# Mean of gathered item embeddings per user, projected with bias

A Trainium2 kernel in raw Bass, and a series of changes to it. Each change is traced through the code, then its result is given.

For each of eight tiles of 128 users, VectorE sorts the ids, GpSimd gathers the first 26 table rows of every user by indirect DMA, and TensorE (diagonal matmuls into `turned`) and VectorE (into `sums`) add them. Up to 14 further ids per user are placed on spare partitions, gathered into `rest_rows` and added by a matmul; a branch handles whatever remains. The mean is transposed, split into high and low float32r parts and multiplied with weight blocks of 500 columns (NB = 25), split the same way into five slots of `w_hi` and `w_lo`. A unit is one (load, tile) product; a tile joins the stream of loads at `JOIN[t]` and catches up on up to four earlier loads, while ScalarE or VectorE moves each PSUM bank to `stage` and SP stores it. Every engine runs its own program, and counted semaphores alone order the engines.

## The inputs

The reference program's inputs, by name, type and shape:

~~~text
r_sequence_ids: int32 [1024, 200]
L0_rec_emb_table: float32 [12500, 512]
L0_rec_proj_w: float32 [512, 12500]
L0_rec_proj_b: float32 [12500]
~~~

## The kernel

This version passes the check below.

~~~python
import concourse.bass as bass
from concourse import mybir
from contextlib import ExitStack
def mean_embedding_projection(nc, ids, table, proj, bias, out, FAST=26,
                              JOIN=(0, 10, 14, 17, 20, 22, 24, 26)):
    F32, F32R, BF16 = mybir.dt.float32, mybir.dt.float32r, mybir.dt.bfloat16
    I32, U32 = mybir.dt.int32, mybir.dt.uint32
    ALU, ACT, AX = mybir.AluOpType, mybir.ActivationFunctionType, mybir.AxisListType
    P = 128
    USERS, SEQ = ids.shape
    ITEMS, HID = table.shape
    TILES = USERS // P
    K = HID // P
    TOP = 8
    BW = 500
    NB = ITEMS // BW
    BACK = 1
    TURNS = TOP // BACK
    ROUNDS = 5
    SORTED = ROUNDS * TOP
    REST = SORTED - FAST
    REST_AT = 14
    LISTED = -(-FAST // TOP) * TOP
    RAW, SPLIT, BIAS, ROWS, PLACED, BANKS = 2, 5, 4, 12, 2, 6
    CH = 2
    ON_PE, DIAGS = ((0, FAST), (18, FAST), (24, FAST)), 4
    RAW_MORE, MORE_LOADS = 2, 16
    ACT_TILES, BOTH_TILES = 1, 5
    PART_AT = (0, 32, 64)
    BIAS_ROWS = PART_AT[-1] + NB
    COLS = FAST * TILES
    GROUP, STAGE = 1, 11
    AGAIN = LISTED - FAST
    MORE = -(-(SEQ - FAST) // TOP)
    KEY_OPS = 4
    SORT_OPS = KEY_OPS + 2 * ROUNDS
    SORT_NEXT, SELECT_NEXT = (1, 5, 9, 13, 17), 19
    TURN_AHEAD, MEAN_AHEAD, REST_AHEAD, SUM_AHEAD = 1, 3, 3, 3
    RAW_AT = TILES * (SEQ + -(-(SEQ - FAST) // TOP))
    VALUES, PLACE, TOTALS, BEFORE = P, P + REST, 2 * P, 2 * P + 2 * TILES
    assert NB * BW == ITEMS and FAST % CH == 0 and ROWS % CH == 0 and STAGE * GROUP * BW >= TILES * SEQ
    assert len(SORT_NEXT) == ROUNDS and PLACE < TOTALS
    assert NB <= PART_AT[1] and BIAS_ROWS <= P
    start = [max(0, q - (SPLIT - 1)) if t else 0 for t, q in enumerate(JOIN)]
    LOADS = start[-1] + NB
    steps = []
    for q in range(LOADS):
        for t in range(1, TILES):
            if JOIN[t] == q:
                steps += [(x, t, 1) for x in range(start[t], q)]
        here = [t for t in range(TILES) if JOIN[t] <= q < start[t] + NB]
        steps.append((q, here[0], len(here)))
    units = [(q, first + m) for q, first, n in steps for m in range(n)]
    UNITS = len(units)
    assert UNITS == TILES * NB
    first_unit = [min(r for r, (x, _) in enumerate(units) if x == q) for q in range(LOADS)]
    last_unit = [max(r for r, (x, _) in enumerate(units) if x == q) for q in range(LOADS)]
    joined = [min(r for r, (_, x) in enumerate(units) if x == t) for t in range(TILES)]
    stores, at = [], 0
    for q, first, n in steps:
        for m in range(0, n, GROUP):
            stores.append((at + m, q, first + m, min(GROUP, n - m)))
        at += n
    by_act = [r < joined[ACT_TILES] or r < joined[BOTH_TILES] and r % 2 == 0 for r in range(UNITS)]
    nth_moved = [sum(by_act[x] == by_act[r] for x in range(r)) for r in range(UNITS)]
    late = sorted({units[r][0] for r in range(UNITS) if not by_act[r]})
    late_first = [min(r for r, (x, _) in enumerate(units) if x == q and not by_act[r]) for q in late]
    late_last = [max(r for r, (x, _) in enumerate(units) if x == q and not by_act[r]) for q in late]
    pe_columns = [range(*ON_PE[t]) if t < len(ON_PE) else range(0) for t in range(TILES)]
    by_pe = [j in pe_columns[t] for t in range(TILES) for j in range(FAST)]
    nth = [sum(by_pe[x] == by_pe[c] for x in range(c)) for c in range(COLS)]
    dve_last = [max((c for c in range(FAST * t, FAST * (t + 1)) if not by_pe[c]), default=None) for t in range(TILES)]
    assert all(at % CH == 0 for pair in ON_PE for at in pair)
    GATHER_LEAD = 5
    def column_due(c):
        t, j = divmod(c, FAST)
        if by_pe[c]:
            return joined[t] - 2
        begin, end = joined[t - 1] - 2 if t > 1 else 0, joined[t] - SUM_AHEAD
        return begin + (end - begin) * j // (dve_last[t] - FAST * t)
    ONCE = RAW + RAW_MORE
    raw_slot = [q if q <= ONCE else (q - 1) % ONCE if q < MORE_LOADS else q % RAW for q in range(LOADS)]
    raw_turn = [sum(raw_slot[x] == raw_slot[q] for x in range(q + 1)) for q in range(LOADS)]
    raw_last = [max((x for x in range(q) if raw_slot[x] == raw_slot[q]), default=None) for q in range(LOADS)]
    assert MORE_LOADS < JOIN[TILES // 2] and RAW_AT + BW <= (STAGE - K) * BW
    split_due = [None] * SPLIT + [min(last_unit[q - SPLIT] + 1, first_unit[q] - 1) for q in range(SPLIT, LOADS)]
    w_view = proj.rearrange("(k p) n -> p k n", p=P)
    out_view = out.rearrange("(m p) n -> p m n", p=P)
    ids_view = ids.rearrange("(m p) s -> p m s", p=P)
    bias_view = bias.rearrange("(b n) -> b n", n=BW)
    ctx = ExitStack()
    with ctx:
        def sb(name, shape, dt):
            return ctx.enter_context(nc.sbuf_tensor(name, shape, dt))
        def sem(name):
            return ctx.enter_context(nc.semaphore(name))
        ids_sb = sb("ids_sb", [P, TILES, SEQ], I32)
        shift = sb("shift", [P, SEQ], F32)
        key = sb("key", [P, SEQ], F32)
        top = sb("top", [P, TILES, SORTED], F32)
        index = sb("index", [P, TILES, SORTED], U32)
        count = sb("count", [P, TILES], F32)
        count1 = sb("count1", [P, TILES], F32)
        inv_count = sb("inv_count", [P, TILES], F32)
        limit = sb("limit", [P, MORE], I32)
        ones = sb("ones", [P, 1], F32)
        zero = sb("zero", [P, 1], F32)
        hit = sb("hit", [1, TILES, MORE], F32)
        rounds_f = sb("rounds_f", [1, 2 * TILES], F32)
        need = sb("need", [1, 2 * TILES], I32)
        many = sb("many", [P, 2 * TILES], BF16)
        fits = sb("fits", [P, TILES], F32)
        misses = sb("misses", [P, TILES], F32)
        rest = sb("rest", [P, TILES], BF16)
        before = sb("before", [P, TILES], F32)
        through = sb("through", [P, TILES], F32)
        ones_b = sb("ones_b", [P, P], BF16)
        earlier = sb("earlier", [P, P], BF16)
        slot_col = sb("slot_col", [P, 1], I32)
        slots = sb("slots", [P, P], F32)
        own_slot = sb("own_slot", [P, 1], F32)
        select = sb("select", [P, P], F32)
        mask = sb("mask", [P, TILES, FAST], F32)
        diag = sb("diag", [P, DIAGS, P], F32)
        bias_parts = sb("bias_parts", [BIAS_ROWS, BW], BF16)
        pick = sb("pick", [BIAS_ROWS, NB], BF16)
        placed = sb("placed", [P, PLACED, P], F32)
        rank = sb("rank", [P, 1], F32)
        chosen = sb("chosen", [P, REST], F32)
        value = sb("value", [P, 1], F32)
        rest_index = sb("rest_index", [P, TILES], U32)
        rest_rows = sb("rest_rows", [P, HID], F32)
        rest_mean = sb("rest_mean", [P, HID], F32)
        rows = sb("rows", [P, ROWS, HID], F32)
        mean = sb("mean", [P, HID], F32)
        ident = sb("ident", [P, P], F32)
        with ExitStack() as over_means:
            raw_more = []
            for part in ("hi", "lo"):
                over_means.enter_context(nc.sbuf_tensor(f"before_raw_{part}", [P, TILES // 2, K * P], F32))
                raw_more.append(over_means.enter_context(nc.sbuf_tensor(f"raw_at_{part}", [P, K, BW], F32)))
                over_means.enter_context(nc.sbuf_tensor(f"behind_raw_{part}", [P, TILES // 2 * K * P - K * BW], F32))
        mean_hi = sb("mean_hi", [P, TILES, K * P], F32R)
        mean_lo = sb("mean_lo", [P, TILES, K * P], F32R)
        fb_key = sb("fb_key", [P, SEQ + AGAIN], F32)
        fb_top = sb("fb_top", [P, TOP], F32)
        fb_index = sb("fb_index", [P, TOP], U32)
        fb_rows = sb("fb_rows", [P, BACK, HID], F32)
        w_raw = sb("w_raw", [P, RAW, K, BW], F32)
        with ExitStack() as over_halves:
            last_halves = []
            for part in ("hi", "lo"):
                over_halves.enter_context(nc.sbuf_tensor(f"before_diags_{part}", [P, SPLIT - 1, K, BW], F32))
                last_halves.append(over_halves.enter_context(nc.sbuf_tensor(f"diags_at_{part}", [P, K * BW], F32)))
        w_hi = sb("w_hi", [P, SPLIT, K, BW], F32R)
        w_lo = sb("w_lo", [P, SPLIT, K, BW], F32R)
        bias_sb = sb("bias_sb", [P, BIAS, BW], F32)
        stage = sb("stage", [P, STAGE, GROUP, BW], F32)
        slot_row = diag[:, 0].bitcast(I32)
        first_diags = [half[:, P * i:P * (i + 1)] for half in last_halves for i in range(K * BW // P)]
        start_area = stage[:].rearrange("p g m n -> p (g m n)")
        valid = start_area[:, 0:TILES * SEQ].rearrange("p (t s) -> p t s", t=TILES)
        over = start_area[:, TILES * SEQ:TILES * (SEQ + MORE)].rearrange("p (t r) -> p t r", t=TILES)
        raw_once = start_area[:, (STAGE - K) * BW:].rearrange("p (k n) -> p k n", k=K)
        bias_raw = start_area[0:BIAS_ROWS, RAW_AT:RAW_AT + BW]
        acc = ctx.enter_context(nc.psum_tensor("acc", [P, BANKS, 512], F32))
        turned = ctx.enter_context(nc.psum_tensor("turned", [P, K * P], F32))
        sums = ctx.enter_context(nc.psum_tensor("sums", [P, HID], F32))
        overs = sums[0:1]
        first_list = acc[:, BANKS - 1]
        s_ids0 = sem("first_ids_loaded")
        s_ids = sem("ids_loaded")
        s_const = sem("constants_set")
        s_ident = sem("identity_built")
        s_sort = sem("sort_steps")
        s_index = sem("index_ready")
        s_totals = sem("totals_summed")
        s_before = sem("places_summed")
        s_select = sem("select_steps")
        s_listed = sem("rests_listed")
        s_placed = sem("places_ready")
        s_slot = sem("slot_steps")
        s_rest_index = sem("rest_index_ready")
        s_rest_zeroed = sem("rest_rows_zeroed")
        s_rest_rows = sem("rest_rows_gathered")
        s_rest = sem("rests_summed")
        s_rest_mean = sem("rest_means_ready")
        s_count = sem("count_steps")
        s_overs = sem("overs_summed")
        s_need = sem("needs_ready")
        s_zeroed = sem("rows_zeroed")
        s_rows = [sem(f"rows_gathered{i}") for i in range(ROWS)]
        s_added = sem("columns_added_by_tensor")
        s_summed = sem("columns_summed")
        s_cleared = sem("sums_cleared")
        s_mean = sem("means_ready")
        s_turned = sem("means_turned")
        s_mean_hi = sem("mean_hi_ready")
        s_mean_lo = sem("mean_lo_ready")
        s_fb = [sem(f"branch_steps{t}") for t in range(TILES)]
        s_fb_go = sem("branch_index_ready")
        s_fb_rows = sem("branch_rows_gathered")
        s_pool_passed = sem("pool_passed")
        s_dve_passed = sem("dve_passed")
        s_raw = [sem(f"w_loaded{i}") for i in range(RAW + RAW_MORE + 1)]
        s_bias = [sem(f"bias_loaded{i}") for i in range(BIAS)]
        s_w_hi = sem("w_hi_ready")
        s_w_lo = sem("w_lo_ready")
        s_product = sem("products_done")
        s_moved_by_act = sem("banks_freed_by_act")
        s_moved_by_dve = sem("banks_freed_by_dve")
        s_masks = sem("masks_ready")
        s_diag = sem("diagonals_ready")
        s_bias_zero = sem("bias_rows_zeroed")
        s_bias_raw = sem("bias_rows_loaded")
        s_bias_hi = sem("bias_high_ready")
        s_bias_parts = sem("bias_split_steps")
        s_pick = sem("pick_steps")
        s_stored = [sem(f"stored{i}") for i in range(STAGE)]
        block = ctx.enter_context(nc.Block())
        def further(engine, t):
            return engine.value_load(need[0:1, t + TILES:t + TILES + 1], min_val=0, max_val=MORE)
        def further_before(engine, t):
            return engine.value_load(need[0:1, t:t + 1], min_val=0, max_val=MORE * TILES)
        def wait_moved(engine, r):
            engine.wait_ge(s_moved_by_act if by_act[r] else s_moved_by_dve, nth_moved[r] + 1)
        def wait_used(engine, c):
            engine.wait_ge(s_added if by_pe[c] else s_summed, nth[c] + 1)
        def raw(q):
            if raw_slot[q] == ONCE:
                return raw_once
            return w_raw[:, raw_slot[q]] if raw_slot[q] < RAW else raw_more[raw_slot[q] - RAW][:]
        def diagonal_of(c):
            return first_diags[c] if c < FAST else diag[:, nth[c] % DIAGS]
        def list_of(t):
            return turned if t else first_list
        @block.sync
        def _(sp):
            def load_w(q):
                if raw_last[q] is not None:
                    sp.wait_ge(s_w_lo, raw_last[q] + 1)
                sp.dma_start(raw(q), w_view[:, :, bass.ts(q % NB, BW)]).then_inc(s_raw[raw_slot[q]], 16)
            def load_bias(i):
                if i >= BIAS:
                    wait_moved(sp, late_last[i - BIAS])
                sp.dma_start(bias_sb[:, i % BIAS], bias_view[late[i] % NB:late[i] % NB + 1].to_broadcast([P, BW])).then_inc(
                    s_bias[i % BIAS], 16)
            def store(g):
                r, q, first, n = stores[g]
                wait_moved(sp, r + n - 1)
                sp.dma_start(out_view[:, first:first + n, bass.ts(q % NB, BW)],
                             stage[:, g % STAGE, 0:n]).then_inc(s_stored[g % STAGE], 16)
            sp.dma_start(ids_sb[:, 0], ids_view[:, 0]).then_inc(s_ids0, 16)
            sp.dma_start(ids_sb[:, 1:], ids_view[:, 1:]).then_inc(s_ids, 16)
            for q in range(RAW):
                load_w(q)
            sp.wait_ge(s_bias_zero, 1)
            for at in PART_AT:
                sp.dma_start(bias_raw[at:at + NB], bias_view).then_inc(s_bias_raw, 16)
            first_loads = [q for q in range(LOADS) if raw_last[q] is None or raw_last[q] < SPLIT]
            for q in first_loads[RAW:]:
                load_w(q)
                if q == ONCE:
                    for i in range(BIAS):
                        load_bias(i)
            sp.wait_ge(s_bias_parts, 3)
            for r in range(UNITS):
                for g in range(len(stores)):
                    if stores[g][0] + stores[g][3] - 1 == r:
                        store(g)
                for q in range(len(first_loads), LOADS):
                    if split_due[raw_last[q]] == r:
                        load_w(q)
                for i in range(BIAS, len(late)):
                    if r == late_last[i - BIAS]:
                        load_bias(i)
            for i in range(STAGE):
                sp.wait_ge(s_stored[i], 16 * len(range(i, len(stores), STAGE)))
        @block.gpsimd
        def _(pool):
            def alone():
                pool.sem_inc(s_pool_passed, 1)
            pool.memset(ident[:], 0.0).then_inc(s_ident, 1)
            pool.wait_ge(s_ident, 1)
            pool.affine_select(out=ident[:], in_=ident[:], compare_op=ALU.not_equal, fill=1.0, base=0,
                               pattern=[[-1, P]], channel_multiplier=1).then_inc(s_ident, 1)
            pool.iota(limit[:], pattern=[[TOP, MORE]], base=FAST, channel_multiplier=0).then_inc(s_ident, 1)
            pool.iota(slot_row, pattern=[[1, P]], base=0, channel_multiplier=0).then_inc(s_ident, 1)
            pool.iota(slot_col[:], pattern=[[1, 1]], base=0, channel_multiplier=1).then_inc(s_ident, 1)
            pool.memset(ones_b[:], 1.0).then_inc(s_ident, 1)
            pool.wait_ge(s_ident, 6)
            pool.affine_select(out=earlier[:], in_=ones_b[:], compare_op=ALU.is_ge, fill=0.0, base=-1,
                               pattern=[[1, P]], channel_multiplier=-1).then_inc(s_ident, 1)
            def gather(dst, column):
                return pool.indirect_dma_start(
                    out=dst, out_offset=None, in_=table,
                    in_offset=bass.IndirectOffsetOnAxis(ap=column, axis=0),
                    bounds_check=ITEMS - 1, oob_is_err=False)
            for t in range(TILES):
                for j in range(FAST):
                    c = FAST * t + j
                    if j == REST_AT:
                        pool.wait_ge(s_rest_index, t + 1)
                        if t:
                            pool.wait_ge(s_rest, t)
                        else:
                            pool.wait_ge(s_rest_zeroed, 1)
                        alone()
                        gather(rest_rows[:], rest_index[:, t:t + 1]).then_inc(s_rest_rows, 16)
                    if j % TOP == 0:
                        pool.wait_ge(s_index, ROUNDS * t + j // TOP + 1)
                    if c % CH == 0:
                        if c < ROWS:
                            pool.wait_ge(s_zeroed, c // CH + 1)
                        else:
                            wait_used(pool, c - ROWS + CH - 1)
                        if t > 1 and column_due(c) > GATHER_LEAD:
                            wait_moved(pool, column_due(c) - GATHER_LEAD - 1)
                        alone()
                    elif j % TOP == 0:
                        alone()
                    gather(rows[:, c % ROWS], index[:, t, j:j + 1]).then_inc(s_rows[c % ROWS], 16)
                pool.wait_ge(s_need, 1)
                rounds = further(pool, t)
                with pool.If(rounds > 0):
                    rounds_before = further_before(pool, t)
                    with pool.Fori(0, rounds) as r:
                        for turn in range(TURNS):
                            pool.wait_ge(s_fb_go, TURNS * (rounds_before + r) + (turn + 1))
                            alone()
                            for c in range(BACK):
                                gather(fb_rows[:, c], fb_index[:, BACK * turn + c:BACK * turn + c + 1]).then_inc(
                                    s_fb_rows, 16)
        @block.scalar
        def _(act):
            def clear(g):
                nc.scalar.activation(rows[:, CH * g:CH * (g + 1)].rearrange("p c d -> p (c d)"),
                                     zero[:, 0:1].to_broadcast([P, CH * HID]), ACT.Copy).then_inc(s_zeroed, 1)
            def diagonal(c):
                if nth[c] >= len(pe_columns[0]) + DIAGS:
                    act.wait_ge(s_added, nth[c] - DIAGS + 1)
                t, j = divmod(c, FAST)
                nc.scalar.activation(diagonal_of(c), ident[:], ACT.Copy, scale=mask[:, t, j:j + 1]).then_inc(s_diag, 1)
            def move_out(r):
                g = max(x for x in range(len(stores)) if stores[x][0] <= r)
                if r == stores[g][0] and g >= STAGE:
                    act.wait_ge(s_stored[g % STAGE], 16 * (g // STAGE))
                act.wait_ge(s_product, r + 1)
                nc.scalar.activation(stage[:, g % STAGE, r - stores[g][0]], acc[:, r % BANKS, 0:BW],
                                     ACT.Copy).then_inc(s_moved_by_act, 1)
            def w_high(q):
                if q >= SPLIT:
                    act.wait_ge(s_product, last_unit[q - SPLIT] + 1)
                if q == SPLIT - 1:
                    act.wait_ge(s_added, len(pe_columns[0]))
                act.wait_ge(s_raw[raw_slot[q]], 16 * raw_turn[q])
                nc.scalar.activation(w_hi[:, q % SPLIT], raw(q), ACT.Copy).then_inc(s_w_hi, 1)
            def mean_high(t):
                act.wait_ge(s_turned, t + 1)
                if t == TILES // 2:
                    act.wait_ge(s_w_lo, MORE_LOADS)
                nc.scalar.activation(mean_hi[:, t], turned[:], ACT.Copy).then_inc(s_mean_hi, 1)
            def place(t):
                act.wait_ge(s_rest_index, t + 1)
                nc.scalar.activation(placed[:, t % PLACED], list_of(t)[:, 0:P], ACT.Copy).then_inc(s_placed, 1)
            def rest_share(t):
                if t < len(ON_PE):
                    act.wait_ge(s_added, sum(len(x) for x in pe_columns[0:t + 1]))
                act.wait_ge(s_rest, t + 1)
                nc.scalar.activation(rest_mean[:], turned[:], ACT.Copy,
                                     scale=inv_count[:, t:t + 1]).then_inc(s_rest_mean, 1)
            act.wait_ge(s_const, 1)
            for g in range(ROWS // CH):
                clear(g)
            nc.scalar.activation(rest_rows[:], zero[:, 0:1].to_broadcast([P, HID]), ACT.Copy).then_inc(s_rest_zeroed, 1)
            w_high(0)
            act.wait_ge(s_masks, 2)
            for c in pe_columns[0][0:8]:
                diagonal(c)
            w_high(1)
            act.wait_ge(s_bias_raw, 16 * len(PART_AT))
            nc.scalar.activation(bias_parts[:], bias_raw, ACT.Copy).then_inc(s_bias_hi, 1)
            for c in pe_columns[0][8:]:
                diagonal(c)
            place(0)
            w_high(2)
            w_high(3)
            rest_share(0)
            mean_high(0)
            w_high(4)
            for r in range(UNITS):
                if r in joined[:-1]:
                    place(joined.index(r) + 1)
                if r + TURN_AHEAD in joined[1:]:
                    mean_high(joined.index(r + TURN_AHEAD))
                for t in range(1, TILES):
                    if r + (2 if t < len(ON_PE) else REST_AHEAD) == joined[t]:
                        rest_share(t)
                for c in range(FAST, COLS):
                    if by_pe[c] and column_due(c) == r + 1:
                        diagonal(c)
                for q in range(SPLIT, LOADS):
                    if split_due[q] == r:
                        w_high(q)
                if by_act[r]:
                    move_out(r)
        @block.vector
        def _(dve):
            def alone():
                dve.sem_inc(s_dve_passed, 1)
            def keys(dst, t, step, at):
                dve.tensor_scalar(shift[:], ids_sb[:, t], 0.0, float(ITEMS), ALU.is_lt, ALU.mult).then_inc(step, 1)
                dve.wait_ge(step, at + 1)
                dve.tensor_tensor(dst, shift[:], ids_sb[:, t], ALU.add).then_inc(step, 1)
                dve.wait_ge(step, at + 2)
                dve.tensor_scalar(dst, dst, 0.0, -1.0, ALU.max, ALU.mult).then_inc(step, 1)
                dve.wait_ge(step, at + 3)
                dve.tensor_scalar(dst, dst, float(ITEMS), 0.0, ALU.add, ALU.max).then_inc(step, 1)
                dve.wait_ge(step, at + 4)
            def sort(t, r):
                at = SORT_OPS * t
                if r == 0:
                    keys(key[:], t, s_sort, at)
                eight = top[:, t, TOP * r:TOP * (r + 1)]
                dve.max(eight, key[:]).then_inc(s_sort, 1)
                dve.wait_ge(s_sort, at + KEY_OPS + 2 * r + 1)
                dve.tensor_scalar(index[:, t, TOP * r:TOP * (r + 1)], eight, -1.0, float(ITEMS),
                                  ALU.mult, ALU.add).then_inc(s_index, 1)
                dve.match_replace(key[:], eight, key[:], -1.0).then_inc(s_sort, 1)
                dve.wait_ge(s_sort, at + KEY_OPS + 2 * r + 2)
            def add_further(t):
                rounds = further(dve, t)
                with dve.If(rounds > 0):
                    rounds_before = further_before(dve, t)
                    keys(fb_key[:, 0:SEQ], t, s_fb[t], 0)
                    at = KEY_OPS
                    for r in range(LISTED // TOP):
                        dve.max(fb_top[:], fb_key[:, 0:SEQ]).then_inc(s_fb[t], 1)
                        dve.wait_ge(s_fb[t], at + 2 * r + 1)
                        dve.match_replace(fb_key[:, 0:SEQ], fb_top[:], fb_key[:, 0:SEQ], -1.0).then_inc(s_fb[t], 1)
                        dve.wait_ge(s_fb[t], at + 2 * r + 2)
                    at += 2 * (LISTED // TOP) + 1
                    dve.tensor_copy(fb_key[:, SEQ:], fb_top[:, TOP - AGAIN:]).then_inc(s_fb[t], 1)
                    dve.wait_ge(s_fb[t], at)
                    per_round = TOP + 2
                    with dve.Fori(0, rounds) as r:
                        step = per_round * r + at
                        dve.max(fb_top[:], fb_key[:]).then_inc(s_fb[t], 1)
                        dve.wait_ge(s_fb[t], step + 1)
                        alone()
                        dve.match_replace(fb_key[:], fb_top[:], fb_key[:], -1.0).then_inc(s_fb[t], 1)
                        dve.tensor_scalar(fb_index[:], fb_top[:], -1.0, float(ITEMS), ALU.mult, ALU.add)
                        for turn in range(TURNS):
                            dve.memset(fb_rows[:], 0.0).then_inc(s_fb_go, 1)
                            done = TURNS * (rounds_before + r) + (turn + 1)
                            dve.wait_ge(s_fb_rows, 16 * BACK * done)
                            for c in range(BACK):
                                dve.tensor_tensor(sums[:], sums[:], fb_rows[:, c], ALU.add).then_inc(s_fb[t], 1)
                                dve.wait_ge(s_fb[t], step + (2 + BACK * turn + c + 1))
                            alone()
            def add_column(c):
                t, j = divmod(c, FAST)
                dve.wait_ge(s_rows[c % ROWS], 16 * (c // ROWS + 1))
                if j == 0:
                    dve.wait_ge(s_mean, t)
                    dve.tensor_scalar(sums[:], rows[:, c % ROWS], mask[:, t, j:j + 1], None, ALU.mult).then_inc(s_summed, 1)
                else:
                    dve.wait_ge(s_summed, nth[c])
                    dve.scalar_tensor_tensor(sums[:], rows[:, c % ROWS], mask[:, t, j:j + 1], sums[:], ALU.mult,
                                             ALU.add).then_inc(s_summed, 1)
            def choose(t):
                if t:
                    dve.wait_ge(s_listed, t)
                dve.tensor_scalar(select[:], slots[:], through[:, t:t + 1], None, ALU.is_lt).then_inc(s_select, 1)
                dve.wait_ge(s_select, 2 * t + 1)
                dve.scalar_tensor_tensor(select[:], slots[:], before[:, t:t + 1], select[:], ALU.is_ge,
                                         ALU.mult).then_inc(s_select, 1)
            def fill_slots(t):
                dve.wait_ge(s_listed, t + 1)
                dve.tensor_scalar(rank[:], list_of(t)[:, PLACE:PLACE + 1], -1.0, own_slot[:], ALU.mult, ALU.add).then_inc(s_slot, 1)
                dve.wait_ge(s_slot, 3 * t + 1)
                dve.scalar_tensor_tensor(chosen[:], slots[:, 0:REST], rank[:], list_of(t)[:, VALUES:VALUES + REST],
                                         ALU.is_equal, ALU.mult).then_inc(s_slot, 1)
                dve.wait_ge(s_slot, 3 * t + 2)
                dve.tensor_reduce(value[:], chosen[:], AX.X, ALU.add).then_inc(s_slot, 1)
                dve.wait_ge(s_slot, 3 * t + 3)
                dve.tensor_scalar(rest_index[:, t:t + 1], value[:], -1.0, float(ITEMS),
                                  ALU.mult, ALU.add).then_inc(s_rest_index, 1)
            def sum_further(t):
                if t:
                    dve.wait_ge(s_summed, nth[dve_last[t]] + 1)
                else:
                    dve.memset(sums[:], 0.0).then_inc(s_cleared, 1)
                    dve.wait_ge(s_cleared, 1)
                add_further(t)
            def mean_of(t):
                if t:
                    dve.wait_ge(s_turned, t)
                dve.wait_ge(s_rest_mean, t + 1)
                dve.scalar_tensor_tensor(mean[:], sums[:], inv_count[:, t:t + 1], rest_mean[:], ALU.mult,
                                         ALU.add).then_inc(s_mean, 1)
            def mean_low(t):
                dve.wait_ge(s_mean_hi, t + 1)
                dve.tensor_tensor(mean_lo[:, t], turned[:], mean_hi[:, t].bitcast(F32), ALU.subtract).then_inc(
                    s_mean_lo, 1)
            def w_low(q):
                dve.wait_ge(s_w_hi, q + 1)
                half = K // 2
                dve.tensor_tensor(w_lo[:, q % SPLIT, 0:half], raw(q)[:, 0:half],
                                  w_hi[:, q % SPLIT, 0:half].bitcast(F32), ALU.subtract)
                dve.tensor_tensor(w_lo[:, q % SPLIT, half:], raw(q)[:, half:],
                                  w_hi[:, q % SPLIT, half:].bitcast(F32), ALU.subtract).then_inc(s_w_lo, 1)
            def move_out(r):
                q, _ = units[r]
                g = max(x for x in range(len(stores)) if stores[x][0] <= r)
                i = late.index(q)
                if r == late_first[i]:
                    dve.wait_ge(s_bias[i % BIAS], 16 * (i // BIAS + 1))
                if r == stores[g][0] and g >= STAGE:
                    dve.wait_ge(s_stored[g % STAGE], 16 * (g // STAGE))
                dve.wait_ge(s_product, r + 1)
                dve.tensor_tensor(stage[:, g % STAGE, r - stores[g][0]], acc[:, r % BANKS, 0:BW],
                                  bias_sb[:, i % BIAS], ALU.add).then_inc(s_moved_by_dve, 1)
            dve.memset(zero[:], 0.0).then_inc(s_const, 1)
            dve.memset(ones[:], 1.0).then_inc(s_const, 1)
            dve.memset(bias_raw, 0.0).then_inc(s_bias_zero, 1)
            dve.wait_ge(s_ids0, 16)
            for r in range(ROUNDS):
                sort(0, r)
            dve.wait_ge(s_ids, 16)
            dve.tensor_scalar(valid, ids_sb[:], float(ITEMS), None, ALU.is_lt).then_inc(s_count, 1)
            dve.wait_ge(s_count, 1)
            dve.tensor_reduce(count[:], valid, AX.X, ALU.add).then_inc(s_count, 1)
            dve.wait_ge(s_count, 2)
            dve.tensor_scalar(many[:, 0:TILES], count[:], -float(FAST), 0.0, ALU.add, ALU.max).then_inc(s_count, 1)
            dve.tensor_scalar(many[:, TILES:], count[:], float(SORTED), None, ALU.is_gt).then_inc(s_count, 1)
            dve.tensor_scalar(count1[:], count[:], 1.0, None, ALU.max).then_inc(s_count, 1)
            dve.wait_ge(s_ident, 7)
            dve.tensor_tensor(over, count[:].rearrange("p (t o) -> p t o", o=1).to_broadcast([P, TILES, MORE]),
                              limit[:].rearrange("p (o r) -> p o r", o=1).to_broadcast([P, TILES, MORE]),
                              ALU.is_gt).then_inc(s_count, 1)
            dve.tensor_copy(slots[:], slot_row).then_inc(s_masks, 1)
            dve.wait_ge(s_masks, 1)
            dve.tensor_tensor(mask[:], count[:].rearrange("p (t o) -> p t o", o=1).to_broadcast([P, TILES, FAST]),
                              slots[:, 0:FAST].rearrange("p (o j) -> p o j", o=1).to_broadcast([P, TILES, FAST]),
                              ALU.is_gt).then_inc(s_masks, 1)
            dve.tensor_copy(own_slot[:], slot_col[:])
            dve.wait_ge(s_count, 5)
            dve.reciprocal(inv_count[:], count1[:]).then_inc(s_count, 1)
            dve.wait_ge(s_totals, 1)
            dve.tensor_scalar(misses[:], first_list[:, TOTALS + TILES:TOTALS + 2 * TILES], 0.5, None, ALU.is_lt).then_inc(s_count, 1)
            dve.wait_ge(s_count, 8)
            dve.scalar_tensor_tensor(fits[:], first_list[:, TOTALS:TOTALS + TILES], P + 0.5, misses[:], ALU.is_lt,
                                     ALU.mult).then_inc(s_count, 1)
            dve.wait_ge(s_count, 9)
            dve.tensor_tensor(rest[:], many[:, 0:TILES], fits[:], ALU.mult).then_inc(s_count, 1)
            dve.tensor_scalar(misses[:], fits[:], -1.0, 1.0, ALU.mult, ALU.add).then_inc(s_count, 1)
            dve.wait_ge(s_overs, 1)
            dve.tensor_scalar(hit[:].rearrange("o t r -> o (t r)"), overs[0:1, 0:TILES * MORE], 1.0, None,
                              ALU.min).then_inc(s_count, 1)
            dve.wait_ge(s_before, 1)
            dve.tensor_copy(before[:], first_list[:, BEFORE:BEFORE + TILES]).then_inc(s_count, 1)
            dve.wait_ge(s_count, 13)
            dve.tensor_tensor(through[:], before[:], rest[:], ALU.add).then_inc(s_count, 1)
            dve.wait_ge(s_count, 14)
            choose(0)
            dve.tensor_tensor(hit[:], hit[:], misses[0:1].rearrange("o (t r) -> o t r", r=1).to_broadcast([1, TILES, MORE]),
                              ALU.mult).then_inc(s_count, 1)
            fill_slots(0)
            low, lowest = (slice(at, at + NB) for at in PART_AT[1:])
            dve.tensor_tensor(pick[:], ident[0:BIAS_ROWS, 0:NB], ident[0:BIAS_ROWS, low], ALU.add).then_inc(s_pick, 1)
            dve.wait_ge(s_pick, 1)
            dve.tensor_tensor(pick[:], pick[:], ident[0:BIAS_ROWS, lowest], ALU.add).then_inc(s_pick, 1)
            dve.wait_ge(s_count, 15)
            dve.memset(rounds_f[:, 0:1], 0.0)
            for t in range(1, TILES):
                dve.tensor_reduce(rounds_f[:, t:t + 1], hit[:, 0:t].rearrange("o t r -> o (t r)"), AX.X, ALU.add)
            dve.tensor_reduce(rounds_f[:, TILES:], hit[:], AX.X, ALU.add).then_inc(s_count, 1)
            dve.wait_ge(s_count, 16)
            dve.tensor_copy(need[:], rounds_f[:]).then_inc(s_need, 1)
            dve.wait_ge(s_need, 1)
            w_low(0)
            w_low(1)
            for r in range(ROUNDS):
                sort(1, r)
            dve.wait_ge(s_bias_hi, 1)
            dve.tensor_tensor(bias_parts[low], bias_raw[low], bias_parts[low], ALU.subtract)
            dve.tensor_tensor(bias_raw[lowest], bias_raw[lowest], bias_parts[lowest], ALU.subtract).then_inc(s_bias_parts, 1)
            dve.wait_ge(s_bias_parts, 1)
            dve.tensor_copy(bias_parts[lowest], bias_raw[lowest]).then_inc(s_bias_parts, 1)
            dve.wait_ge(s_bias_parts, 2)
            dve.tensor_tensor(bias_parts[lowest], bias_raw[lowest], bias_parts[lowest], ALU.subtract).then_inc(
                s_bias_parts, 1)
            choose(1)
            w_low(2)
            sum_further(0)
            w_low(3)
            for r in range(ROUNDS):
                sort(2, r)
            mean_of(0)
            mean_low(0)
            for c in range(FAST, FAST + 4):
                add_column(c)
            fill_slots(1)
            w_low(4)
            for r in range(UNITS):
                if not by_act[r]:
                    move_out(r)
                if r and r in joined[:-1]:
                    fill_slots(joined.index(r) + 1)
                for q in range(SPLIT, LOADS):
                    if split_due[q] == r:
                        w_low(q)
                for t in range(1, len(ON_PE)):
                    if r + 2 == joined[t]:
                        mean_of(t)
                for c in range(FAST, COLS):
                    if not by_pe[c] and column_due(c) == r and c >= FAST + 4:
                        add_column(c)
                        t, j = divmod(c, FAST)
                        if 1 < t and t + 1 < TILES and j in SORT_NEXT:
                            sort(t + 1, SORT_NEXT.index(j))
                        if t + 1 < TILES and j == (SELECT_NEXT if t > 1 else 15):
                            choose(t + 1)
                for t in range(1, TILES):
                    if r + MEAN_AHEAD == joined[t]:
                        sum_further(t)
                        if t >= len(ON_PE):
                            mean_of(t)
                if r + TURN_AHEAD + 1 in joined[1:]:
                    mean_low(joined.index(r + TURN_AHEAD + 1))
        @block.tensor
        def _(pe):
            def turn(t):
                pe.wait_ge(s_mean, t + 1)
                if t:
                    pe.wait_ge(s_mean_lo, t)
                for k in range(K):
                    last = nc.tensor.transpose(turned[:, k * P:(k + 1) * P], mean[:, k * P:(k + 1) * P], ident[:])
                last.then_inc(s_turned, 1)
            def list_rest(t):
                pe.wait_ge(s_select, 2 * t + 2)
                if t:
                    pe.wait_ge(s_mean_lo, t)
                place_in = list_of(t)
                nc.tensor.transpose(place_in[:, 0:P], select[:], ident[:])
                nc.tensor.matmul(place_in[:, VALUES:VALUES + REST], select[:], top[:, t, FAST:SORTED], start=True, stop=True)
                nc.tensor.matmul(place_in[:, PLACE:PLACE + 1], select[:], before[:, t:t + 1],
                                 start=True, stop=True).then_inc(s_listed, 1)
            def sum_rest(t):
                pe.wait_ge(s_placed, t + 1)
                pe.wait_ge(s_rest_rows, 16 * (t + 1))
                nc.tensor.matmul(turned[:], placed[:, t % PLACED], rest_rows[:], start=t > 0,
                                 stop=t >= len(ON_PE)).then_inc(s_rest, 1)
            def sum_column(c):
                t, j = divmod(c, FAST)
                pe.wait_ge(s_rows[c % ROWS], 16 * (c // ROWS + 1))
                pe.wait_ge(s_diag, nth[c] + 1)
                nc.tensor.matmul(turned[:], diagonal_of(c), rows[:, c % ROWS], start=j == 0,
                                 stop=j == FAST - 1).then_inc(s_added, 1)
            pe.wait_ge(s_count, 6)
            pe.wait_ge(s_const, 2)
            pe.wait_ge(s_ident, 7)
            nc.tensor.matmul(first_list[:, TOTALS:TOTALS + 2 * TILES], ones_b[:], many[:], start=True, stop=True).then_inc(s_totals, 1)
            nc.tensor.matmul(overs[0:1, 0:TILES * MORE], ones[:], start_area[:, TILES * SEQ:TILES * (SEQ + MORE)],
                             start=True, stop=True).then_inc(s_overs, 1)
            pe.wait_ge(s_count, 10)
            nc.tensor.matmul(first_list[:, BEFORE:BEFORE + TILES], earlier[:], rest[:], start=True, stop=True).then_inc(s_before, 1)
            pe.wait_ge(s_count, 14)
            list_rest(0)
            for c in pe_columns[0]:
                if c == FAST - CH:
                    sum_rest(0)
                sum_column(c)
            turn(0)
            pe.wait_ge(s_bias_parts, 3)
            pe.wait_ge(s_pick, 2)
            for r in range(UNITS):
                for t in range(1, TILES):
                    if r == (column_due(FAST * t + ON_PE[t][0]) if t < len(ON_PE) else joined[t] - REST_AHEAD):
                        sum_rest(t)
                for c in range(FAST, COLS):
                    if by_pe[c] and column_due(c) == r:
                        sum_column(c)
                if r + TURN_AHEAD in joined[1:]:
                    turn(joined.index(r + TURN_AHEAD))
                q, t = units[r]
                if r == first_unit[q]:
                    pe.wait_ge(s_w_lo, q + 1)
                if r >= BANKS:
                    wait_moved(pe, r - BANKS)
                bank = acc[:, r % BANKS, 0:BW]
                if r == joined[t]:
                    pe.wait_ge(s_mean_hi, t + 1)
                for part in range(3):
                    if r == joined[t] and part == 2:
                        pe.wait_ge(s_mean_lo, t + 1)
                    for k in range(K):
                        hi, lo = (x[:, t, k * P:(k + 1) * P] for x in (mean_hi, mean_lo))
                        high, low = (x[:, q % SPLIT, k] for x in (w_hi, w_lo))
                        first, second = ((hi, high), (hi, low), (lo, high))[part]
                        last = nc.tensor.matmul(bank, first, second, start=part + k == 0,
                                                stop=part == 2 and k == K - 1 and not by_act[r])
                if r in joined[:-1]:
                    list_rest(t + 1)
                if by_act[r]:
                    last = nc.tensor.matmul(bank, pick[:, q % NB:q % NB + 1].to_broadcast([BIAS_ROWS, P]), bias_parts[:],
                                            start=False, stop=True)
                last.then_inc(s_product, 1)
_INS = ["r_sequence_ids", "L0_rec_emb_table", "L0_rec_proj_w", "L0_rec_proj_b"]
def kernel(**inputs):
    import numpy as _np
    import concourse.bacc as _bacc
    from concourse import mybir as _mybir
    from concourse.bass_utils import run_bass_kernel_spmd as _run
    nc = _bacc.Bacc("TRN2", target_bir_lowering=False, num_devices=1)
    arrays, args = {}, []
    for name in _INS:
        a = _np.ascontiguousarray(inputs[name])
        arrays[f"in_{name}_dram"] = a
        args.append(nc.dram_tensor(f"in_{name}_dram", a.shape, _mybir.dt.from_np(a.dtype), kind="ExternalInput").ap())
    shape = (arrays["in_r_sequence_ids_dram"].shape[0], arrays["in_L0_rec_proj_w_dram"].shape[1])
    args.append(nc.dram_tensor("out_0_dram", shape, _mybir.dt.float32, kind="ExternalOutput").ap())
    mean_embedding_projection(nc, *args)
    r = _run(nc, [arrays], core_ids=[0])
    return r.results[0]["out_0_dram"]
~~~

## The check

Each version is built for the chip and then run in the instruction-level simulator with its race detector on. The run must end, and the outputs must be finite and agree with the reference within bounds. A version can fail by a data race (a PSUM bank conflict among them), a semaphore race, a deadlock, NaN or inf, wrong values, a read of memory that it has not written, or a refusal by the build. The simulator fills memory that was never written with NaN and refuses most reads of bytes that still belong to an earlier tile.

## Change 1, to the kernel above

~~~diff
--- before.py
+++ after.py
@@ -21,7 +21,7 @@
     REST = SORTED - FAST
     REST_AT = 14
     LISTED = -(-FAST // TOP) * TOP
-    RAW, SPLIT, BIAS, ROWS, PLACED, BANKS = 2, 5, 4, 12, 2, 6
+    RAW, SPLIT, BIAS, ROWS, PLACED, BANKS = 2, 5, 5, 12, 2, 6
     CH = 2
     ON_PE, DIAGS = ((0, FAST), (18, FAST), (24, FAST)), 4
     RAW_MORE, MORE_LOADS = 2, 16
@@ -71,11 +71,11 @@
     nth = [sum(by_pe[x] == by_pe[c] for x in range(c)) for c in range(COLS)]
     dve_last = [max((c for c in range(FAST * t, FAST * (t + 1)) if not by_pe[c]), default=None) for t in range(TILES)]
     assert all(at % CH == 0 for pair in ON_PE for at in pair)
-    GATHER_LEAD = 5
+    GATHER_LEAD, PAUSE_AT = 5, 4
     def column_due(c):
         t, j = divmod(c, FAST)
         if by_pe[c]:
-            return joined[t] - 2
+            return joined[t] - 2 - (FAST - 1 - j) // 3
         begin, end = joined[t - 1] - 2 if t > 1 else 0, joined[t] - SUM_AHEAD
         return begin + (end - begin) * j // (dve_last[t] - FAST * t)
     ONCE = RAW + RAW_MORE
@@ -130,7 +130,6 @@
         value = sb("value", [P, 1], F32)
         rest_index = sb("rest_index", [P, TILES], U32)
         rest_rows = sb("rest_rows", [P, HID], F32)
-        rest_mean = sb("rest_mean", [P, HID], F32)
         rows = sb("rows", [P, ROWS, HID], F32)
         mean = sb("mean", [P, HID], F32)
         ident = sb("ident", [P, P], F32)
@@ -314,6 +313,8 @@
                             pool.wait_ge(s_zeroed, c // CH + 1)
                         else:
                             wait_used(pool, c - ROWS + CH - 1)
+                        if c == FAST + PAUSE_AT:
+                            pool.wait_ge(s_mean_lo, 1)
                         if t > 1 and column_due(c) > GATHER_LEAD:
                             wait_moved(pool, column_due(c) - GATHER_LEAD - 1)
                         alone()
@@ -367,7 +368,7 @@
                 if t < len(ON_PE):
                     act.wait_ge(s_added, sum(len(x) for x in pe_columns[0:t + 1]))
                 act.wait_ge(s_rest, t + 1)
-                nc.scalar.activation(rest_mean[:], turned[:], ACT.Copy,
+                nc.scalar.activation(mean[:], turned[:], ACT.Copy,
                                      scale=inv_count[:, t:t + 1]).then_inc(s_rest_mean, 1)
             act.wait_ge(s_const, 1)
             for g in range(ROWS // CH):
@@ -497,7 +498,7 @@
                 if t:
                     dve.wait_ge(s_turned, t)
                 dve.wait_ge(s_rest_mean, t + 1)
-                dve.scalar_tensor_tensor(mean[:], sums[:], inv_count[:, t:t + 1], rest_mean[:], ALU.mult,
+                dve.scalar_tensor_tensor(mean[:], sums[:], inv_count[:, t:t + 1], mean[:], ALU.mult,
                                          ALU.add).then_inc(s_mean, 1)
             def mean_low(t):
                 dve.wait_ge(s_mean_hi, t + 1)
~~~

The change drops `rest_mean`, lets `rest_share` write `mean` and `mean_of` update it in place, adds a `bias_sb` slot, spreads TensorE's column due points, and pauses one gather on `s_mean_lo`. Two things are to be checked: whether `rest_share(t)` writes `mean` only after the transposes of `turn(t - 1)` have read it, and whether `mean_low(0)` needs no gather from the paused one onward.

`turn(t - 1)` reads `mean` in K transposes, and the last one raises `s_turned` to t. MATMULs complete in program order (the Trainium skill, page on TensorE), so that count covers all of them. ScalarE waits for it in `mean_high(t - 1)`, which stands ahead of `rest_share(t)` in its program: `mean_high(0)` precedes the unit loop, and later unit `joined[t - 1] - 1` precedes `joined[t] - 3` (`joined[t] - 2` for tile 2). `mean_of(t)` waits for `s_rest_mean` at t + 1, so its in-place update reads tile t's share.

The paused gather is column 30, which is even and so enters the `c % CH == 0` branch. `mean_low(0)` depends on `s_added` at 26 (columns 0 to 25), the rest gather before column 14 and tile 0's branch, all ahead of column 30 on GpSimd. VectorE's first tile 1 columns, 26 to 29, follow `mean_low(0)`.

`bias_sb` grows by 2000 bytes and `rest_mean` frees 2048. `sum_rest(t)` keeps the due point of the tile's first TensorE column and is issued before it, so `start=t > 0` still opens the sum. In tile 1 that column, 44, now falls due at unit 6; its gather needs column 33 added, which is due at VectorE's unit 2.

Verdict: it passes the check.

Result: the version passed the check.

## Change 2, on top of change 1

~~~diff
--- before.py
+++ after.py
@@ -45,11 +45,12 @@
     LOADS = start[-1] + NB
     steps = []
     for q in range(LOADS):
-        for t in range(1, TILES):
-            if JOIN[t] == q:
-                steps += [(x, t, 1) for x in range(start[t], q)]
         here = [t for t in range(TILES) if JOIN[t] <= q < start[t] + NB]
-        steps.append((q, here[0], len(here)))
+        if q in JOIN[1:]:
+            steps.append((q, here[0], len(here) - 1))
+            steps += [(x, here[-1], 1) for x in range(start[here[-1]], q + 1)]
+        else:
+            steps.append((q, here[0], len(here)))
     units = [(q, first + m) for q, first, n in steps for m in range(n)]
     UNITS = len(units)
     assert UNITS == TILES * NB
@@ -313,8 +314,6 @@
                             pool.wait_ge(s_zeroed, c // CH + 1)
                         else:
                             wait_used(pool, c - ROWS + CH - 1)
-                        if c == FAST + PAUSE_AT:
-                            pool.wait_ge(s_mean_lo, 1)
                         if t > 1 and column_due(c) > GATHER_LEAD:
                             wait_moved(pool, column_due(c) - GATHER_LEAD - 1)
                         alone()
~~~

The change runs the existing tiles' units of a joining load before the new tile's catch-up units, which now include that load, and removes the gather's wait on `s_mean_lo`. Two things are to be checked: whether five `bias_sb` slots hold every bias row still needed across a join, and whether the `w_hi` and `w_lo` slots keep their loads until the catch-up units have read them.

Loads 10, 11, 12 and on are consecutive in `late`, after 6 and 8. With five slots, loads 13 and 14, first moved by VectorE at units 21 and 23, share theirs with loads 6 and 8, last moved at 11 and 13, and a load q from 15 on shares its slot with load q - 5. At a join, `range(start[here[-1]], q + 1)` covers loads q - 4 to q: at most five rows, all in different slots. Load q - 5 is not read once load q has begun. Close pairs confirm it: load 16 is last moved by VectorE at unit 55 and load 21 first at 61; load 18 at 70 and load 23 at 75; load 20 at 87 and load 25 at 92. Each `load_bias(i)` therefore waits for an earlier unit than the one that needs it.

`w_high(q)` waits for `s_product` at `last_unit[q - SPLIT] + 1`, and `w_low(q)` follows it through `s_w_hi`, so no slot is overwritten before its last product. The same five-load window puts that last unit ahead of `first_unit[q]`: load 10 ends at unit 24 and load 15 starts at 29, load 13 ends at 38 and load 18 starts at 43.

Without the pause, gather 30 keeps `wait_used` for column 19, which protects its `rows` slot.

Verdict: it passes the check.

Result: the version passed the check.

## Change 3, on top of change 2

~~~diff
--- before.py
+++ after.py
@@ -21,7 +21,7 @@
     REST = SORTED - FAST
     REST_AT = 14
     LISTED = -(-FAST // TOP) * TOP
-    RAW, SPLIT, BIAS, ROWS, PLACED, BANKS = 2, 5, 5, 12, 2, 6
+    RAW, SPLIT, BIAS, ROWS, PLACED, BANKS = 2, 5, 4, 12, 2, 6
     CH = 2
     ON_PE, DIAGS = ((0, FAST), (18, FAST), (24, FAST)), 4
     RAW_MORE, MORE_LOADS = 2, 16
@@ -314,6 +314,8 @@
                             pool.wait_ge(s_zeroed, c // CH + 1)
                         else:
                             wait_used(pool, c - ROWS + CH - 1)
+                        if c == FAST + PAUSE_AT:
+                            pool.wait_ge(s_mean_lo, 1)
                         if t > 1 and column_due(c) > GATHER_LEAD:
                             wait_moved(pool, column_due(c) - GATHER_LEAD - 1)
                         alone()
~~~

The change sets `BIAS` back from 5 to 4 and makes the gather of column `FAST + PAUSE_AT` wait for the first `s_mean_lo`. Two things are to be checked: whether VectorE reaches `mean_low(0)` without that gather or a later one, and whether every `load_bias(i)` waits only for units that come before `late_first[i]` in the order of `units`.

`mean_low(0)` rests on `s_added` at 26, the rest gather before column 14 and tile 0's branch. GpSimd issues the gathers for all of these ahead of column 30, and `add_column` of columns 26 to 29 follows `mean_low(0)` on VectorE. The paused gather is not in that chain.

`late` begins 6, 8, 10, 11, 12, so load 16 has index 8 and load 20 index 12; with `BIAS` at 4 both use slot 0. At load 20 tiles 0 to 3 take units 51 to 54, and tile 4's catch-up over loads 16 to 20 takes 55 to 59. VectorE moves the odd units here, so `late_first[12]` is 51 while `late_last[8]` is 55.

In `move_out(51)` VectorE waits for `s_bias[0]` at 64; entries 0, 4 and 8 have given 48. SP issues `load_bias(12)` in its iteration 55, behind the store of unit 51, which needs `s_moved_by_dve` at 21. VectorE has moved units 11 to 49, 20 of them, and the next is unit 51 itself. SP waits for VectorE and VectorE for SP.

Verdict: it deadlocks.

Result: the version deadlocked.

~~~text
DeadlockException: Deadlock detected!
simulate(): machine quiescent with 5 timeline(s) still parked — deadlock:
  Core 0: DVE waits for SP, SP waits for DVE.
  The program has branches, so an instruction said to be still to come may never run.
  Core 0: DVE is stuck at I-4091 (EventSemaphore, just before kernel.py:524): bias_loaded0 (Sem157) is 48 and must be >= 64. SP I-235 (DMACopy, kernel.py:246) would add 16, but comes 5 instructions after I-225, where SP is stuck; 6 more instructions would add to it.
  Core 0: SP is stuck at I-225 (DMACopy, kernel.py:251): banks_freed_by_dve (Sem165) is 20 and must be >= 21. DVE I-4092 (TensorTensor, kernel.py:524) would add 1, but comes 1 instruction after I-4091, where DVE is stuck; 139 more instructions would add to it.
[cut]
~~~

## Change 4, to the kernel above

~~~diff
--- before.py
+++ after.py
@@ -72,6 +72,7 @@
     dve_last = [max((c for c in range(FAST * t, FAST * (t + 1)) if not by_pe[c]), default=None) for t in range(TILES)]
     assert all(at % CH == 0 for pair in ON_PE for at in pair)
     GATHER_LEAD = 5
+    LATE_LOAD, REST_FIRST_AT = 7, 18
     def column_due(c):
         t, j = divmod(c, FAST)
         if by_pe[c]:
@@ -185,6 +186,7 @@
         s_rest_rows = sem("rest_rows_gathered")
         s_rest = sem("rests_summed")
         s_rest_mean = sem("rest_means_ready")
+        s_further_mean = sem("first_further_mean_ready")
         s_count = sem("count_steps")
         s_overs = sem("overs_summed")
         s_need = sem("needs_ready")
@@ -259,6 +261,8 @@
                 sp.dma_start(bias_raw[at:at + NB], bias_view).then_inc(s_bias_raw, 16)
             first_loads = [q for q in range(LOADS) if raw_last[q] is None or raw_last[q] < SPLIT]
             for q in first_loads[RAW:]:
+                if q == LATE_LOAD:
+                    sp.wait_ge(s_rows[(FAST - 1) % ROWS], 16 * ((FAST - 1) // ROWS + 1))
                 load_w(q)
                 if q == ONCE:
                     for i in range(BIAS):
@@ -385,7 +389,6 @@
             place(0)
             w_high(2)
             w_high(3)
-            rest_share(0)
             mean_high(0)
             w_high(4)
             for r in range(UNITS):
@@ -493,10 +496,16 @@
                     dve.memset(sums[:], 0.0).then_inc(s_cleared, 1)
                     dve.wait_ge(s_cleared, 1)
                 add_further(t)
+            def first_mean():
+                dve.tensor_scalar(rest_mean[:], sums[:], inv_count[:, 0:1], None, ALU.mult).then_inc(s_further_mean, 1)
+                dve.wait_ge(s_further_mean, 1)
+                dve.wait_ge(s_rest, 1)
+                dve.wait_ge(s_added, len(pe_columns[0]))
+                dve.scalar_tensor_tensor(mean[:], turned[:], inv_count[:, 0:1], rest_mean[:], ALU.mult,
+                                         ALU.add).then_inc(s_mean, 1)
             def mean_of(t):
-                if t:
-                    dve.wait_ge(s_turned, t)
-                dve.wait_ge(s_rest_mean, t + 1)
+                dve.wait_ge(s_turned, t)
+                dve.wait_ge(s_rest_mean, t)
                 dve.scalar_tensor_tensor(mean[:], sums[:], inv_count[:, t:t + 1], rest_mean[:], ALU.mult,
                                          ALU.add).then_inc(s_mean, 1)
             def mean_low(t):
@@ -597,7 +606,7 @@
             w_low(3)
             for r in range(ROUNDS):
                 sort(2, r)
-            mean_of(0)
+            first_mean()
             mean_low(0)
             for c in range(FAST, FAST + 4):
                 add_column(c)
@@ -669,7 +678,7 @@
             pe.wait_ge(s_count, 14)
             list_rest(0)
             for c in pe_columns[0]:
-                if c == FAST - CH:
+                if c == REST_FIRST_AT:
                     sum_rest(0)
                 sum_column(c)
             turn(0)
~~~

The change replaces `rest_share(0)` and `mean_of(0)` with `first_mean` on VectorE, moves `sum_rest(0)` before column 18, lowers the `s_rest_mean` counts by one, and delays one weight load until column 25 is gathered. Two things are to be checked: whether SP's wait on `s_rows` depends on no DMA behind it, and whether `rest_mean` and `turned` stay untouched until `first_mean` has read them.

SP waits for `s_rows[1]` at 48, the third gather into slot 1: columns 1, 13 and 25. The group 24, 25 needs column 13 added (`s_added` at 14), hence diagonal 13 on ScalarE, which stands behind `w_high(1)` and the copy of `bias_raw`. Those need loads 0 and 1 and the three bias DMAs, all issued earlier by SP. `sum_rest(0)` now precedes column 18, after column 13, and its gather precedes column 14. Loads 7 and 8 are split only in the engines' unit loops, so nothing in this chain lies behind the wait.

`first_mean` writes `rest_mean`, waits on `s_further_mean`, then waits for `s_rest` at 1 and `s_added` at 26, so all writes to `turned` are complete. The next writer of `turned` is `turn(0)`, which waits for `s_mean` at 1, raised by `first_mean`'s last instruction. ScalarE's first write of `rest_mean` is `rest_share(1)`, behind `mean_high(0)`, which waits for `s_turned` from `turn(0)`.

`rest_share(1)` now raises `s_rest_mean` to 1, and `mean_of(t)`, called only from t = 1, waits for t.

Verdict: it passes the check.

Result: the version passed the check.

## Change 5, on top of change 4

~~~diff
--- before.py
+++ after.py
@@ -261,8 +261,6 @@
                 sp.dma_start(bias_raw[at:at + NB], bias_view).then_inc(s_bias_raw, 16)
             first_loads = [q for q in range(LOADS) if raw_last[q] is None or raw_last[q] < SPLIT]
             for q in first_loads[RAW:]:
-                if q == LATE_LOAD:
-                    sp.wait_ge(s_rows[(FAST - 1) % ROWS], 16 * ((FAST - 1) // ROWS + 1))
                 load_w(q)
                 if q == ONCE:
                     for i in range(BIAS):
~~~

The change removes SP's wait on `s_rows` before load `LATE_LOAD`, so that load is issued once its raw slot's wait is met. Two things are to be checked: whether the wait on `s_w_lo` in `load_w` alone protects the slot's earlier contents, and whether no other access to the bytes under `raw_more` relied on the removed wait for its order.

Load 7 has raw slot (7 - 1) % 4 = 2, which `raw` maps to `raw_more[0]`, and `raw_last[7]` is 2. `load_w(7)` still waits for `s_w_lo` at 3. `w_low` runs in load order, so 3 is reached by the second subtraction of `w_low(2)`; the first stands before it in VectorE's queue, a strict FIFO (the Trainium skill, page on PSUM). `w_low(2)` itself waited for `s_w_hi` at 3, so ScalarE's read in `w_high(2)` is over too. Both readers of load 2 have finished before the DMA is issued.

The `raw_more` tensors lie over `mean_hi` and `mean_lo` from tile 4 on, behind four tiles of `before_raw`. The first mean written there is that of `mean_high(4)`, which waits for `s_w_lo` at `MORE_LOADS`, 16; `mean_low(4)` follows through `s_mean_hi`. By then `w_low(7)` is done, and from load 16 on `raw_slot` is `q % RAW`, so no load returns to those bytes.

The removed wait counted gathers into `rows`, which shares no bytes with `raw_more`. A wait raises no semaphore, so no count changes.

Verdict: it passes the check.

Result: the version passed the check.

## Change 6, on top of change 4

~~~diff
--- before.py
+++ after.py
@@ -300,6 +300,11 @@
                     out=dst, out_offset=None, in_=table,
                     in_offset=bass.IndirectOffsetOnAxis(ap=column, axis=0),
                     bounds_check=ITEMS - 1, oob_is_err=False)
+            def gather_onto(dst, column):
+                return pool.indirect_dma_start(
+                    out=dst, out_offset=None, in_=table,
+                    in_offset=bass.IndirectOffsetOnAxis(ap=column, axis=0),
+                    bounds_check=ITEMS, oob_is_err=True, compute_op=ALU.add)
             for t in range(TILES):
                 for j in range(FAST):
                     c = FAST * t + j
@@ -323,7 +328,7 @@
                         alone()
                     elif j % TOP == 0:
                         alone()
-                    gather(rows[:, c % ROWS], index[:, t, j:j + 1]).then_inc(s_rows[c % ROWS], 16)
+                    (gather_onto if j else gather)(rows[:, c % ROWS], index[:, t, j:j + 1]).then_inc(s_rows[c % ROWS], 16)
                 pool.wait_ge(s_need, 1)
                 rounds = further(pool, t)
                 with pool.If(rounds > 0):
~~~

The change gathers every column but a tile's first with `gather_onto`, which adds the table row to the `rows` slot and takes `ITEMS` as its bound with `oob_is_err=True`. Two things are to be checked: whether each `rows` slot holds zeros when `gather_onto` adds to it, and whether every `index` value it uses, padding included, names a row inside `table`.

ScalarE's `clear` zeroes the twelve `rows` slots once, which covers columns 1 to 11. Column 12 reuses slot 0, and the waits before it show only that column 0 and column 1 have been added, not that the slot was cleared. `gather_onto` there adds its row to column 0's row. From column 12 on, every column but a tile's first is therefore a sum of rows.

`keys` turns an id into ITEMS minus the id, clipped at 0, so a padding id of ITEMS or more gets key 0. `sort` forms `index` as ITEMS minus the key, so padding becomes exactly ITEMS, while `table` has rows 0 to ITEMS - 1. `gather` excludes that row with `bounds_check=ITEMS - 1`, `oob_is_err=False`; `mask` later cancels the slot. `gather_onto` passes `bounds_check=ITEMS`, so the index is accepted.

A user with fewer than 26 ids below ITEMS thus sends `gather_onto` one row past the end of `table`. That access is refused when the gather runs. The stale sums would show only in the outputs, after the run, so they are met second. A chip would also read past the table.

Verdict: it reads memory that it has not written, or goes out of bounds.

Result: the version read memory that it had not written, or went out of bounds.

~~~text
IndexError: indirect indices [12500] address outside the 6400000-element indirect tensor and the bounds check lets them through
~~~

## Change 7, to the kernel above

~~~diff
--- before.py
+++ after.py
@@ -385,7 +385,6 @@
             place(0)
             w_high(2)
             w_high(3)
-            rest_share(0)
             mean_high(0)
             w_high(4)
             for r in range(UNITS):
~~~

The change removes the call `rest_share(0)` from ScalarE's program, leaving the calls for later tiles in the unit loop. Two things are to be checked: whether `s_rest_mean` can reach 1 for `mean_of(0)` before ScalarE waits on `s_turned` in `mean_high(0)`, and whether `rest_mean` holds tile `t`'s own share when `s_rest_mean` reaches `t + 1`.

`s_rest_mean` is raised only in `rest_share`. With the call for tile 0 gone, the first increment on ScalarE is `rest_share(1)`, inside the unit loop at unit `joined[1] - 2`. Ahead of that loop ScalarE runs `mean_high(0)`, which begins with `act.wait_ge(s_turned, t + 1)`, here 1.

`s_turned` is raised by the last transpose of `turn(0)` on TensorE, which starts with `pe.wait_ge(s_mean, t + 1)`, also 1. `s_mean` is raised by `mean_of(0)` on VectorE, which waits for `s_rest_mean` at 1 while it stands at 0. ScalarE waits for TensorE, TensorE for VectorE, and VectorE for an increment behind ScalarE's own wait. The circle is closed, and no tile's mean is ever formed.

At the second place the counts are one short for every tile: `rest_share(t)` would raise `s_rest_mean` to t, while `mean_of(t)` waits for t + 1. That count would belong to the next tile's share, which overwrites `rest_mean`. This is not reached, because all three engines stop at tile 0.

Verdict: it deadlocks.

Result: the version deadlocked.

~~~text
DeadlockException: Deadlock detected!
simulate(): machine quiescent with 16 timeline(s) still parked — deadlock:
  Core 0: ACT waits for PE, PE waits for DVE, DVE waits for ACT.
  The program has branches, so an instruction said to be still to come may never run.
  Core 0: ACT is stuck at I-2405 (Activation, kernel.py:362): means_turned (Sem137) is 0 and must be >= 1. PE I-5695 (Matmult, kernel.py:638) would add 1, but comes 3 instructions after I-5692, where PE is stuck; 7 more instructions would add to it.
  Core 0: PE is stuck at I-5692 (Matmult, kernel.py:638): means_ready (Sem136) is 0 and must be >= 1. DVE I-3044 (TensorScalarPtr, kernel.py:499) would add 1, but DVE is stuck at it; 7 more instructi
~~~
